# A change to a kernel

A Trainium2 kernel in raw Bass. Each change is traced through the code before it is run; then its result is given, and at the end why.

## The inputs

From the reference program:

~~~python
kernel_name = 'mk_conv_preact_d1_conv_nhwc384_r2_fe2ccc'
_drawn_inputs = setup_inputs
def setup_inputs(seed: int=0):
    np.random.seed(seed)
    _w = jnp.asarray
    def _rec_inputs():
        import jax
        import jax.numpy as jnp
        _gk = jax.random.key(seed)
        x = -0.0001204 + 0.9999 * jax.random.normal(jax.random.fold_in(_gk, 1), (8, 56, 88, 192), jnp.float32)
        return x
    x = _rec_inputs()
    def _L0_conv_setup():
        import jax, jax.numpy as jnp
        import numpy as np
        WH, WW = (7, 11)
        NUM_HEADS = 8
        key = jax.random.key(seed)
        ks = jax.random.split(key, 5)
        B, H, W, C = (8, 56, 88, 192)
        x = jax.random.normal(ks[0], (B, H, W, C), dtype=jnp.float32)
        s = 1.0 / np.sqrt(C)
        qkv_w = jax.random.normal(ks[1], (C, 3 * C), dtype=jnp.float32) * s
        qkv_b = jax.random.normal(ks[2], (3 * C,), dtype=jnp.float32) * 0.02
        proj_w = jax.random.normal(ks[3], (C, C), dtype=jnp.float32) * s
        proj_b = jax.random.normal(ks[4], (C,), dtype=jnp.float32) * 0.02
        return {'x': x, 'qkv_w': qkv_w, 'qkv_b': qkv_b, 'proj_w': proj_w, 'proj_b': proj_b}
    _L0_conv_all = _L0_conv_setup()
    _L0_conv_in = {k: v for k, v in _L0_conv_all.items() if k in ('qkv_w', 'qkv_b', 'proj_w', 'proj_b')}
    del _L0_conv_all
    return {'x': x, 'L0_conv_qkv_w': _L0_conv_in['qkv_w'], 'L0_conv_qkv_b': _L0_conv_in['qkv_b'], 'L0_conv_proj_w': _L0_conv_in['proj_w'], 'L0_conv_proj_b': _L0_conv_in['proj_b']}
def setup_inputs(seed=0):
    import zlib
    import numpy as np
    out = dict(_drawn_inputs(seed))
    spreads = {}
    factors = {'L0_conv_qkv_b': 2.72, 'L0_conv_proj_b': 2.989}
    for name, (base, spread) in spreads.items():
        noise = np.random.default_rng([zlib.crc32(name.encode()), seed]).standard_normal(out[name].shape)
        drawn = base * np.exp(spread * noise) if base else spread * noise
        out[name] = jnp.asarray(drawn.astype(out[name].dtype))
    for name, factor in factors.items():
        out[name] = (out[name] * factor).astype(out[name].dtype)
    return out
~~~

## The kernel

This version passes the check below. Parts that the changes do not touch are left out, as marked.

~~~python
import math
from contextlib import ExitStack
import concourse.bass as bass
from concourse import mybir
F32 = mybir.dt.float32
F32R = mybir.dt.float32r
F16 = mybir.dt.float16
ALU = mybir.AluOpType
ACT = mybir.ActivationFunctionType
AXIS = mybir.AxisListType
RMAX = bass.bass_isa.ReduceOp.max
BATCH, HEIGHT, WIDTH, CH = 8, 56, 88, 192
WIN_H, WIN_W = 7, 11
TOK = WIN_H * WIN_W
TOKE = TOK + 1
HEADS, HD = 8, 24
GROUPS, GCH = 32, 6
EPS = 1e-5
NWC = WIDTH // WIN_W
STRIPS = 2
ROWS = STRIPS * WIN_H
PART = ROWS * NWC
BLOCKS = BATCH * HEIGHT // ROWS
BLOCKS_IMG = HEIGHT // ROWS
WINS = STRIPS * NWC
PAIRS = WINS // 2
N_PAIRS = BLOCKS * PAIRS
TILES = WIN_W
COLS = WINS * TOK
CA, CB = 128, CH - 128
ROW_G, NG, NJ = 32, 4, 2
AUG = HD + 1
STEP_TILES = [(0, 2), (2, 2), (4, 2), (6, 1), (7, 1), (8, 1), (9, 1), (10, 1)]
BODY = 2
SLOTS = BODY * PAIRS
LAST_IT = BLOCKS // BODY - 1
PREP_LEAD = PAIRS + 2
X_LEAD = PAIRS + 1
O_LAG = 2
P_LAG = PAIRS + O_LAG
Y_LAG = PAIRS - 2
V_BUFS = 4
FULL = 128
PAD = FULL - TOK
AUG_ONE = 32768.0
MARGIN = 4.0
LOG_SHIFT = math.log(64.0)
A_HI, B_BOTH, A_LO = range(3)
def window_attention(nc, x, qkv_w, qkv_b, proj_w, proj_b, out):
    x_blk = x.rearrange("b (s r) (w c) d -> (b s) (r w) (c d)", r=ROWS, c=WIN_W)
    out_blk = out.rearrange("b (s r) (w c) d -> (b s) (r w) (c d)", r=ROWS, c=WIN_W)
    with ExitStack() as ctx:
        def sb(name, shape, dt=F32):
            return ctx.enter_context(nc.sbuf_tensor(name, shape, dt))
        def sem(name):
            return ctx.enter_context(nc.semaphore(name))
        ident = sb("ident", [128, 128])
        ident16 = sb("ident16", [128, 128], F16)
# ... lines 59 to 62 left out
        PARTS = ("hiA", "loA", "hiB", "loB")
        wqk = {k: sb(f"wqk_{k}", [128, 4, NG, ROW_G], F16) for k in PARTS}
        wv = {k: sb(f"wv_{k}", [128, CH], F16) for k in PARTS}
        wp = {k: sb(f"wp_{k}", [128, CH], F16) for k in PARTS}
# ... lines 67 to 69 left out
        bias_out = sb("bias_out", [PART, CH])
        big_parts, big_own, big = sb("big_parts", [128, 4, 3]), sb("big_own", [128, 4]), sb("big", [128, 4])
        big_inv = sb("big_inv", [128, 4])
        exp_scale, out_scale, exp_shift = sb("exp_scale", [128, 1]), sb("out_scale", [128, 1]), sb("exp_shift", [128, 1])
        HALF = 2 * WIN_W
        x_stat = [sb(f"x_stat{h}", [PART, HALF, CH]) for h in range(2)]
        stat6 = sb("stat6", [PART, 2, GROUPS, 6])
        mean_all, var_all = sb("mean_all", [PART, BATCH * GROUPS]), sb("var_all", [PART, BATCH * GROUPS])
        rstd_all, newton = sb("rstd_all", [PART, BATCH * GROUPS]), sb("newton", [PART, BATCH * GROUPS])
        st_dev, st_sq = sb("st_dev", [PART, 2, GROUPS, 2]), sb("st_sq", [PART, 2, GROUPS, 2])
        st_sum = sb("st_sum", [PART, GROUPS])
        x_norm = [sb(f"x_norm{p}", [PART, TILES, CH]) for p in range(2)]
        x_split = [sb(f"x_split{p}", [PART, TILES, 2 * CH], F16) for p in range(2)]
        y_blk = [sb(f"y_blk{p}", [PART, TILES, CH]) for p in range(2)]
        xT = [sb(f"xT{p}", [128, 3, COLS + PAD], F16) for p in range(2)]
        oT = [sb(f"oT{p}", [128, 3, TILES, PART], F16) for p in range(2)]
        def sb_qk(name):
            return sb(name, [128, 4 * TOKE + PAD], F16)
# ... lines 88 to 93 left out
        probs = sb("probs", [TOK, NG * 4 * TOK])
        p_hi = [sb(f"p_hi{p}", [TOK, NG * 4 * TOK + PAD], F16) for p in range(2)]
        p_lo = sb("p_lo", [TOK, NG * 4 * TOK + PAD], F16)
        recip = sb("recip", [TOK, 2 * HEADS, 1])
        o_sb = sb("o_sb", [TOK, 2, CH])
        o_split = sb("o_split", [TOK, 2, 2 * CH], F16)
        ps_s = ctx.enter_context(nc.psum_tensor("ps_s", [128, NG, 512], F32))
        ps_q = ctx.enter_context(nc.psum_tensor("ps_q", [128, 512], F32))
        ps_k = ctx.enter_context(nc.psum_tensor("ps_k", [128, 512], F32))
        ps_a = ctx.enter_context(nc.psum_tensor("ps_a", [128, 512], F32))
        ps_b = ctx.enter_context(nc.psum_tensor("ps_b", [128, 512], F32))
        ps_b16 = ps_b[:, :].bitcast(F16)
        pe_scores, pe_scoresT, pe_max = sem("pe_scores"), sem("pe_scoresT"), sem("pe_max_added")
        pe_q, pe_k, pe_v = sem("pe_q"), sem("pe_k"), sem("pe_v")
        pe_av, pe_oT, pe_proj, pe_xT = sem("pe_av"), sem("pe_oT"), sem("pe_proj"), sem("pe_xT")
        act_q, act_k, act_v, act_exp = sem("act_q"), sem("act_k"), sem("act_v"), sem("act_exp")
        act_o, act_xT = sem("act_o"), sem("act_xT")
        dve_max, dve_q, dve_k, dve_v = sem("dve_max"), sem("dve_q"), sem("dve_k"), sem("dve_v")
        dve_norm, dve_recip = sem("dve_norm"), sem("dve_recip")
        dve_oT, dve_out = sem("dve_oT"), sem("dve_out")
        pool_p, pool_o, pool_x, pool_y = sem("pool_p"), sem("pool_o"), sem("pool_x"), sem("pool_y")
# ... lines 115 to 117 left out
        pool_x_steps, pool_passed = sem("pool_x_steps"), sem("pool_passed")
# ... lines 119 to 125 left out
        def reach(eng, semaphore, count):
            if isinstance(count, int) and count <= 0:
                return
            eng.wait_ge(semaphore, count)
        def exists(index, limit=N_PAIRS):
            return not isinstance(index, int) or 0 <= index < limit
        def parity(s):
            return (s // PAIRS) % 2
        def slots(eng, slot):
            for s in range(-PREP_LEAD, SLOTS):
                slot(0, s)
            with eng.Fori(1, LAST_IT) as it:
                base = eng.snap(it * SLOTS)
                for s in range(SLOTS):
                    slot(base, s)
            for s in range(SLOTS + P_LAG + 1):
                slot(LAST_IT * SLOTS, s)
        def xT_tokens(buf, chunk, c):
            v = xT[buf][:, chunk, 0:COLS].rearrange("p (t w c r) -> p t w c r", t=STRIPS, w=NWC, c=WIN_W)
            return v[:, :, :, c, :]
        def xT_psum(chunk, c):
            at = (3 * c + chunk) * PART
            return ps_b16[:, at:at + PART].rearrange("p (t r w) -> p t w r", t=STRIPS, r=WIN_H)
        def oT_tokens(buf, chunk, pair):
            strip, w = 2 * pair // NWC, 2 * pair % NWC
            v = oT[buf][:, chunk, :, :].rearrange("p c (t r w) -> p t w c r", t=STRIPS, r=WIN_H)
            return v[:, strip, w:w + 2, :, :]
        def oT_psum(chunk):
            at = 2 * chunk * TOKE
            return ps_b16[:, at:at + 2 * TOKE].rearrange("p (w n) -> p w n", w=2)[:, :, 0:TOK]\
                .rearrange("p w (c r) -> p w c r", c=WIN_W)
        def scores(row0=0):
            return ps_s[row0:row0 + TOK, :, 0:4 * TOKE].rearrange("p g (a n) -> p g a n", a=4)[:, :, :, 0:TOK]
        def by_window(t, j):
            return t[:, 2 * j * TOKE:2 * (j + 1) * TOKE].rearrange("p (w n) -> p w n", w=2)[:, :, 0:TOK]
        block = ctx.enter_context(nc.Block())
        @block.sync
        def _(sp):
            sp.dma_start(wA[:, :], qkv_w[0:CA, :]).then_inc(dma_w, 16)
            sp.dma_start(wB[0:CB, :], qkv_w[CA:CH, :]).then_inc(dma_w, 16)
            sp.dma_start(wB[CB:128, :], qkv_w[CA:CH, :]).then_inc(dma_w, 16)
# ... lines 167 to 180 left out
            def load_half(b, h, reads):
                reach(sp, stat_read, reads)
                src = x_blk[bass.ds(b * BLOCKS_IMG + 2 * h, 2), :, :].rearrange("s p f -> p s f")
                sp.dma_start(x_stat[h][:, :, :].rearrange("p (s c) d -> p s (c d)", s=2), src)\
                    .then_inc(dma_stat[h], 16)
# ... lines 186 to 191 left out
            def load_x(c, par, count):
                reach(sp, pool_x, count)
                sp.dma_start(x_norm[par][:, :, :].rearrange("p c d -> p (c d)"), x_blk[c, :, :])\
                    .then_inc(dma_x[par], 16)
            def store_y(c, par, rows_done):
                reach(sp, dve_out, rows_done)
                sp.dma_start(out_blk[c, :, :], y_blk[par][:, :, :].rearrange("p c d -> p (c d)"))\
                    .then_inc(dma_out[par], 16)
            def load_y(c, par, stored):
                reach(sp, dma_out[par], stored)
                sp.dma_start(y_blk[par][:, :, :].rearrange("p c d -> p (c d)"), x_blk[c, :, :])\
                    .then_inc(dma_y[par], 16)
            def step(base, blk, c):
                now = base + blk * PAIRS
                par = blk % 2
                if exists(now + 2 * PAIRS):
                    load_x(c + 2, par, now + PAIRS)
                if exists(now - 2 * PAIRS):
                    store_y(c - 2, par, now - PAIRS)
                if exists(now):
                    load_y(c, par, base + (blk // 2) * 16)
# ... lines 213 to 224 left out
        def _(pool):
            nc.gpsimd.memset(ident[:, :], 0.0).then_inc(pool_const, 1)
            nc.gpsimd.memset(b_qk[:, :], 0.0).then_inc(pool_const, 1)
            nc.gpsimd.memset(zeros[:, :], 0.0).then_inc(pool_const, 1)
            nc.gpsimd.memset(aug[:, 0:2], 0.0).then_inc(pool_const, 1)
            nc.gpsimd.memset(aug[:, 2:4], AUG_ONE).then_inc(pool_const, 1)
            nc.gpsimd.memset(ones[:, :], 1.0).then_inc(pool_const, 1)
            pool.wait_ge(pool_const, 6)
            nc.gpsimd.affine_select(out=ident[:, :], in_=ident[:, :], compare_op=ALU.not_equal, fill=1.0,
                                    base=0, pattern=[[-1, 128]], channel_multiplier=1).then_inc(pool_const, 1)
            pool.wait_ge(weights_big, 1)
            nc.gpsimd.partition_all_reduce(big[:, :], big_own[:, :], 128, RMAX).then_inc(weights_big, 1)
            pool.wait_ge(stats_done, 1)
            pool.wait_ge(setup_done, 1)
            def passed(semaphore, count):
                reach(pool, semaphore, count)
                pool.sem_inc(pool_passed, 1)
            def of_group(table, b, n):
                row = table[:, bass.ds(b * GROUPS, GROUPS)]
                return row.unsqueeze(1).unsqueeze(3).broadcast_to([PART, n, GROUPS, GCH])
            def prepare_x(step, s, b):
                buf = parity(s)
                t0, n = STEP_TILES[s % PAIRS]
                x3, xs = x_norm[buf][:, t0:t0 + n, :], x_split[buf][:, t0:t0 + n, :]
                x4 = x3.rearrange("p c (g k) -> p c g k", k=GCH)
                nc.gpsimd.tensor_tensor(x4, x4, of_group(mean_all, b, n), ALU.subtract).then_inc(pool_x_steps, 1)
                passed(pool_x_steps, step * 3 + 1)
                nc.gpsimd.tensor_tensor(x4, x4, of_group(rstd_all, b, n), ALU.mult).then_inc(pool_x_steps, 1)
                passed(pool_x_steps, step * 3 + 2)
                nc.gpsimd.tensor_copy(xs[:, :, 0:CH], x3).then_inc(pool_x_steps, 1)
                reach(pool, pool_x_steps, step * 3 + 3)
                nc.gpsimd.tensor_tensor(xs[:, :, CH:2 * CA], x3[:, :, CA:CH], xs[:, :, CA:CH], ALU.subtract)
                nc.gpsimd.tensor_tensor(xs[:, :, 2 * CA:3 * CA], x3[:, :, 0:CA], xs[:, :, 0:CA], ALU.subtract)\
                    .then_inc(pool_x, 1)
            def slot(base, s, b_next):
                i = base + s
                if exists(i - O_LAG):
                    reach(pool, act_o, i - O_LAG + 1)
                    nc.gpsimd.tensor_tensor(o_split[:, :, CH:2 * CA], o_sb[:, :, CA:CH], o_split[:, :, CA:CH],
                                            ALU.subtract)
                    nc.gpsimd.tensor_tensor(o_split[:, :, 2 * CA:3 * CA], o_sb[:, :, 0:CA], o_split[:, :, 0:CA],
                                            ALU.subtract).then_inc(pool_o, 1)
                if exists(i - 1):
                    reach(pool, act_exp, i)
                    reach(pool, pe_av, i - 1)
                    nc.gpsimd.tensor_tensor(p_lo[:, 0:16 * TOK], probs[:, :], p_hi[(s - 1) % 2][:, 0:16 * TOK],
                                            ALU.subtract).then_inc(pool_p, 1)
                ahead = (s + PREP_LEAD) // PAIRS
                if exists(i + PREP_LEAD) and (s + PREP_LEAD) % PAIRS == 0:
                    reach(pool, dma_x[ahead % 2], base + 16 * (ahead // 2) + 16)
                    passed(pe_xT, i + PREP_LEAD - PAIRS)
                if exists(i - Y_LAG):
                    r = s - Y_LAG
                    t0, n = STEP_TILES[r % PAIRS]
                    buf = parity(r)
                    if r % PAIRS == 0:
                        reach(pool, dma_y[buf], base + (r // SLOTS) * 16 + 16)
                    y = y_blk[buf][:, t0:t0 + n, :]
                    bias = bias_out[:, :].unsqueeze(1).broadcast_to([PART, n, CH])
                    nc.gpsimd.tensor_tensor(y, y, bias, ALU.add).then_inc(pool_y, 1)
                if exists(i + PREP_LEAD):
                    prepare_x(i + PREP_LEAD, s + PREP_LEAD, b_next(ahead))
            for s in range(-PREP_LEAD, SLOTS):
# ... lines 288 to 293 left out
            for s in range(SLOTS + P_LAG + 1):
                slot(LAST_IT * SLOTS, s, lambda ahead: BATCH - 1)
        @block.scalar
        def _(act):
            act.wait_ge(dve_stat, 2 * BATCH + 1)
            nc.scalar.activation(rstd_all[:, :], var_all[:, :], ACT.Sqrt).then_inc(act_sqrt, 1)
            act.wait_ge(setup_done, 1)
            def slot(base, s):
                i = base + s
                if exists(i - O_LAG):
                    reach(act, dve_norm, i - O_LAG + 1)
                    reach(act, pe_oT, i - O_LAG)
                    nc.scalar.activation(o_split[:, :, 0:CH], o_sb[:, :, :], ACT.Copy).then_inc(act_o, 1)
                if exists(i + 1):
                    k_now, v_now = (s + 1) % 2, (s + 1) % V_BUFS
                    reach(act, pe_v, i + 2)
                    nc.scalar.activation(v_hi[v_now][:, :, 0:HD],
                                         ps_a[0:TOK, 0:2 * CH].rearrange("p (h d) -> p h d", d=HD),
                                         ACT.Copy).then_inc(act_v, 1)
                    reach(act, pe_k, i + 2)
                    for j in range(NJ):
                        last = nc.scalar.activation(by_window(k_hi[k_now], j), by_window(ps_k, j),
                                                    ACT.Identity, bias=b_qk[:, 2 + j:3 + j])
                    last.then_inc(act_k, 1)
                if exists(i + X_LEAD):
                    reach(act, pe_xT, i + X_LEAD + 1)
                    t0, n = STEP_TILES[(s + X_LEAD) % PAIRS]
                    for c in range(n):
                        for chunk in range(3):
                            last = nc.scalar.activation(xT_tokens(parity(s + X_LEAD), chunk, t0 + c),
                                                        xT_psum(chunk, c), ACT.Copy)
                    last.then_inc(act_xT, 1)
                if exists(i):
                    reach(act, pe_scoresT, i + 1)
                    reach(act, pool_p, i)
                    for dst in (probs[:, :], p_hi[s % 2][:, 0:16 * TOK]):
                        last = nc.scalar.activation(dst.rearrange("p (g a n) -> p g a n", g=NG, a=4), scores(),
                                                    ACT.Exp, bias=exp_shift[0:TOK, :], scale=exp_scale[0:TOK, :])
                    last.then_inc(act_exp, 1)
                if exists(i + 1):
                    reach(act, pe_q, i + 2)
                    for j in range(NJ):
                        last = nc.scalar.activation(by_window(q_hi, j), by_window(ps_q, j),
                                                    ACT.Identity, bias=b_qk[:, j:j + 1])
                    last.then_inc(act_q, 1)
            slots(act, slot)
        @block.vector
        def _(dve):
            chained = [0]
            def link(instruction):
                chained[0] += 1
                instruction.then_inc(setup_chain, 1)
                dve.wait_ge(setup_chain, chained[0])
            tt, ts = nc.vector.tensor_tensor, nc.vector.tensor_scalar
            for k in PARTS:
# ... lines 349 to 364 left out
            def magnitude(kind, n, t):
                return nc.vector.tensor_reduce(big_parts[:, kind, n:n + 1], t, AXIS.X, ALU.max,
                                               apply_absolute_value=True)
# ... lines 368 to 398 left out
            def spread(t):
                return t[:, :, :, :].rearrange("p a g e -> p (a g) e")[:, :, 0:HD]
            def heads(w):
                return w[:, 0:2 * CH].rearrange("p (h d) -> p h d", d=HD)
# ... lines 403 to 416 left out
            STEPS = 6
            def stats_of(b):
                done = [0]
                def step(instruction):
                    done[0] += 1
                    instruction.then_inc(stats_chain, 1)
                    dve.wait_ge(stats_chain, b * STEPS + done[0])
# ... lines 424 to 441 left out
            def stat_sum_view():
                return ps_b[0:PART, 0:4 * GROUPS].rearrange("p (h g e) -> p g h e", h=2, g=GROUPS)
            with dve.Fori(0, BATCH) as b:
                stats_of(b)
            nc.vector.nop().then_inc(dve_stat, 1)
            dve.wait_ge(act_sqrt, 1)
            link(nc.vector.reciprocal(rstd_all[:, :], rstd_all[:, :]))
            link(tt(newton[:, :], rstd_all[:, :], rstd_all[:, :], ALU.mult))
            link(tt(newton[:, :], newton[:, :], var_all[:, :], ALU.mult))
            link(ts(newton[:, :], newton[:, :], -0.5, 1.5, ALU.mult, ALU.add))
            tt(rstd_all[:, :], rstd_all[:, :], newton[:, :], ALU.mult).then_inc(stats_done, 1)
            nc.vector.nop().then_inc(setup_done, 1)
            def lo_part(dst, psum, hi, bias=None):
                if bias is None:
                    return tt(dst, psum, hi, ALU.subtract)
                return nc.vector.scalar_tensor_tensor(out=dst, in0=psum, scalar=bias, in1=hi,
                                                      op0=ALU.add, op1=ALU.subtract)
            def slot(base, s):
                i = base + s
                if exists(i - 1 - P_LAG):
                    r = s - 1 - P_LAG
                    t0, n = STEP_TILES[r % PAIRS]
                    reach(dve, pe_proj, i - P_LAG)
                    reach(dve, pool_y, i - P_LAG)
                    y = y_blk[parity(r)][:, t0:t0 + n, :]
                    nc.vector.scalar_tensor_tensor(
                        out=y, in0=ps_b[0:PART, 0:n * CH].rearrange("p (c d) -> p c d", d=CH),
                        scalar=out_scale[0:PART, :], in1=y, op0=ALU.mult, op1=ALU.add).then_inc(dve_out, 1)
                if exists(i):
                    reach(dve, pe_scores, i + 1)
                    nc.vector.tensor_reduce(neg_max[:, :, :, HD:HD + 1].rearrange("p a g e -> p g (a e)"),
                                            scores(), AXIS.X, ALU.max, negate=True).then_inc(dve_max, 1)
                if exists(i + 1):
                    v_now = (s + 1) % V_BUFS
                    reach(dve, act_v, i + 2)
                    lo_part(v_lo[v_now][:, :, 0:HD], ps_a[0:TOK, 0:2 * CH].rearrange("p (h d) -> p h d", d=HD),
                            v_hi[v_now][:, :, 0:HD]).then_inc(dve_v, 1)
                if exists(i):
                    reach(dve, pe_max, i + 1)
                    for j in range(NJ):
                        last = lo_part(by_window(q_lo, j), by_window(ps_q, j), by_window(q_hi, j), b_qk[:, j:j + 1])
                    last.then_inc(dve_q, 1)
                if exists(i + 1):
                    reach(dve, act_k, i + 2)
                    k_now = (s + 1) % 2
                    for j in range(NJ):
                        last = lo_part(by_window(k_lo[k_now], j), by_window(ps_k, j), by_window(k_hi[k_now], j),
                                       b_qk[:, 2 + j:3 + j])
                    last.then_inc(dve_k, 1)
                if exists(i - O_LAG):
                    o = s - O_LAG
                    reach(dve, pe_oT, i - O_LAG + 1)
                    for chunk in range(3):
                        last = nc.vector.tensor_copy(oT_tokens(parity(o), chunk, o % PAIRS), oT_psum(chunk))
                    last.then_inc(dve_oT, 1)
                if exists(i - 1):
                    reach(dve, pe_av, i)
                    reach(dve, pool_o, i - 1)
                    av = ps_a[0:TOK, 0:2 * HEADS * (HD + 1)].rearrange("p (h e) -> p h e", e=HD + 1)
                    nc.vector.reciprocal(recip[:, :, :], av[:, :, HD:HD + 1]).then_inc(dve_recip, 1)
                    reach(dve, dve_recip, i)
                    tt(o_sb[:, :, :].rearrange("p w (h d) -> p (w h) d", d=HD), av[:, :, 0:HD],
                       recip[:, :, :].broadcast_to([TOK, 2 * HEADS, HD]), ALU.mult).then_inc(dve_norm, 1)
            slots(dve, slot)
        @block.tensor
        def _(pe):
            mm = nc.tensor.matmul
            pe.wait_ge(setup_w, 1)
            mm(ps_a[0:PART, 0:CH], bvA_rep[:, :], pA[:, :], start=True, stop=False)
            mm(ps_a[0:PART, 0:CH], bvB_rep[:, :], pB[0:CB, :], start=False, stop=False)
            mm(ps_a[0:PART, 0:CH], ones[0:1, :], b_proj[:, :], start=False, stop=True).then_inc(pe_bias, 1)
            mean_v = stat6[:, :, :, :].rearrange("p h g (e t) -> p (h g) e t", e=2)[:, :, :, 1]
            with pe.Fori(0, BATCH) as b:
                pe.wait_ge(stat_read, b * 2 + 2)
                mm(ps_b[0:PART, 0:4 * GROUPS].rearrange("p (a e) -> p a e", e=2), ones[0:PART, :], mean_v,
                   start=True, stop=True).then_inc(pe_stat, 1)
                pe.wait_ge(dve_stat, b * 2 + 2)
                mm(ps_b[0:PART, 0:4 * GROUPS], ones[0:PART, :],
# ... lines 520 to 522 left out
            def products(dst, pairs, first=True, closes=True):
                for n, (lhsT, rhs) in enumerate(pairs):
                    last = mm(dst, lhsT, rhs, start=first and n == 0, stop=closes and n == len(pairs) - 1,
                              skip_group_check=True)
                return last
            def chunks(t, w, rows_are_tokens):
                both = ((t[:, A_HI, :], w["hiA"]), (t[:, A_HI, :], w["loA"]), (t[:, A_LO, :], w["hiA"]),
                        (t[:, B_BOTH, :], w["hiB"]), (t[0:CB, B_BOTH, :], w["loB"][0:CB, :]))
                return both if rows_are_tokens else tuple((b, a) for a, b in both)
            def qk_projection(bank, which, s, semaphore):
                at = 2 * (s % PAIRS) * TOK
                tokens = xT[parity(s)][:, :, at:at + 2 * TOK]
                for j in range(NJ):
                    w = {k: wqk[k][:, 2 * which + j, :, :].rearrange("p g e -> p (g e)") for k in PARTS}
                    last = products(by_window(bank, j), chunks(tokens, w, False), first=j == 0)
                last.then_inc(semaphore, 1)
            def rows(g):
                return slice(ROW_G * g, ROW_G * g + AUG)
            def slot(base, s):
# ... lines 542 to 554 left out
                if exists(i + 1):
                    if (s + 1) % PAIRS == 0:
                        reach(pe, act_xT, i + 1 + PAIRS)
# ... lines 558 to 578 left out
                if exists(i + X_LEAD):
                    reach(pe, dve_out, i - 1 - P_LAG + 1)
                    if not exists(i - 1 - P_LAG):
                        reach(pe, act_xT, i + X_LEAD)
                    x_step = s + X_LEAD
                    reach(pe, pool_x, i + X_LEAD + 1)
                    t0, n = STEP_TILES[x_step % PAIRS]
                    for c in range(n):
                        for chunk in range(3):
                            at = (3 * c + chunk) * PART
                            last = nc.tensor.transpose(ps_b16[:, at:at + PART],
                                                       x_split[parity(x_step)][:, t0 + c, chunk * 128:(chunk + 1) * 128],
                                                       ident16[0:PART, 0:PART])
                    last.then_inc(pe_xT, 1)
# ... lines 593 to 602 left out
                if exists(i - O_LAG):
                    reach(pe, pool_o, i - O_LAG + 1)
                    reach(pe, act_xT, min(i + X_LEAD + 1, N_PAIRS) if isinstance(i, int) else i + X_LEAD + 1)
                    if not exists(i + X_LEAD):
                        reach(pe, dve_out, i - 1 - P_LAG + 1)
                    for chunk in range(3):
                        for w in range(2):
                            at = (2 * chunk + w) * TOKE
                            last = nc.tensor.transpose(ps_b16[:, at:at + TOK],
                                                       o_split[:, w, chunk * 128:(chunk + 1) * 128],
                                                       ident16[0:TOK, 0:TOK])
                    last.then_inc(pe_oT, 1)
                if exists(i - 1):
                    reach(pe, pool_p, i)
                    reach(pe, dve_v, (i + 2) if exists(i + 1) else i)
                    v_now = (s - 1) % V_BUFS
                    for w in range(2):
                        for j in range(NJ):
                            for g in range(NG):
                                h, at = HEADS * w + NG * j + g, (4 * g + 2 * w + j) * TOK
                                last = products(ps_a[:, h * (HD + 1):(h + 1) * (HD + 1)], (
                                    (p_hi[(s - 1) % 2][:, at:at + FULL], v_hi[v_now][:, h, :]),
                                    (p_hi[(s - 1) % 2][:, at:at + FULL], v_lo[v_now][:, h, :]),
                                    (p_lo[:, at:at + FULL], v_hi[v_now][:, h, :])))
                    last.then_inc(pe_av, 1)
                if exists(i + 1):
                    reach(pe, dve_q, i + 1)
                    qk_projection(ps_q, 0, s + 1, pe_q)
                if exists(i - P_LAG):
                    reach(pe, dve_oT, min(i - O_LAG + 1, N_PAIRS) if isinstance(i, int) else i - O_LAG + 1)
                    if not exists(i - O_LAG):
                        reach(pe, dve_out, i - P_LAG)
                    r = s - P_LAG
                    t0, n = STEP_TILES[r % PAIRS]
                    for c in range(n):
                        weights = {k: wp[k][:, :] for k in PARTS}
                        last = products(ps_b[0:PART, c * CH:(c + 1) * CH],
                                        chunks(oT[parity(r)][:, :, t0 + c, :], weights, True))
                    last.then_inc(pe_proj, 1)
            slots(pe, slot)
def kernel(x, L0_conv_qkv_w, L0_conv_qkv_b, L0_conv_proj_w, L0_conv_proj_b):
    import numpy as np
    import concourse.bacc as bacc
    from concourse.bass_utils import run_bass_kernel_spmd
    nc = bacc.Bacc("TRN2", target_bir_lowering=False, num_devices=1)
    given = {"x": x, "qkv_w": L0_conv_qkv_w, "qkv_b": L0_conv_qkv_b, "proj_w": L0_conv_proj_w, "proj_b": L0_conv_proj_b}
    arrays = {f"in_{name}": np.ascontiguousarray(a) for name, a in given.items()}
    args = [nc.dram_tensor(name, a.shape, mybir.dt.from_np(a.dtype), kind="ExternalInput").ap()
            for name, a in arrays.items()]
    out = nc.dram_tensor("out", (BATCH, HEIGHT, WIDTH, CH), F32, kind="ExternalOutput").ap()
    window_attention(nc, *args, out)
    result = run_bass_kernel_spmd(nc, [arrays], core_ids=[0])
    return result.results[0]["out"]
~~~

## The check

Each version is built for the chip and then run in the instruction-level simulator with its race detector on. The run must end, and the outputs must be finite and agree with the reference within bounds. A version can fail by a data race, a semaphore race, a deadlock, NaN or inf, wrong values, a read of memory that it has not written, or a refusal by the build. The simulator fills memory that was never written with NaN and refuses most reads of bytes that still belong to an earlier tile. The race detector takes semaphore waits and drains, with what follows from them, as order. Queue order serves between TensorE's matmuls and transposes, except in the row-tile case below; on another engine it does not order a compute instruction's write after an earlier compute instruction's read, whatever the distance. It also counts as data races, when nothing orders them, two engines on one PSUM bank and 32-partition quadrant, reads included; two matmuls from different row tiles of one tiling mode into one bank and quadrant; and two Pool instructions in which different Q7 cores both read or both write the same 16 partitions, the cores being counted from each operand's start partition. A wait on an engine's compute instruction covers its earlier compute instructions. Most reads of SBUF or PSUM bytes last written under another tensor's name are refused, padding included.

## Change 1, to the kernel above

~~~diff
--- before.py
+++ after.py
@@ -34,7 +34,8 @@
 BODY = 2
 SLOTS = BODY * PAIRS
 LAST_IT = BLOCKS // BODY - 1
-PREP_LEAD = PAIRS + 2
+NORM_LEAD = PAIRS + 3
+SPLIT_LEAD = PAIRS + 2
 X_LEAD = PAIRS + 1
 O_LAG = 2
 P_LAG = PAIRS + O_LAG
@@ -107,15 +108,15 @@
         pe_q, pe_k, pe_v = sem("pe_q"), sem("pe_k"), sem("pe_v")
         pe_av, pe_oT, pe_proj, pe_xT = sem("pe_av"), sem("pe_oT"), sem("pe_proj"), sem("pe_xT")
         act_q, act_k, act_v, act_exp = sem("act_q"), sem("act_k"), sem("act_v"), sem("act_exp")
-        act_o, act_xT = sem("act_o"), sem("act_xT")
+        act_p, act_o, act_oT, act_x = sem("act_p"), sem("act_o"), sem("act_oT"), sem("act_x")
         dve_max, dve_q, dve_k, dve_v = sem("dve_max"), sem("dve_q"), sem("dve_k"), sem("dve_v")
         dve_norm, dve_recip = sem("dve_norm"), sem("dve_recip")
-        dve_oT, dve_out = sem("dve_oT"), sem("dve_out")
+        dve_xT, dve_out = sem("dve_xT"), sem("dve_out")
         pool_p, pool_o, pool_x, pool_y = sem("pool_p"), sem("pool_o"), sem("pool_x"), sem("pool_y")
         dma_x = [sem(f"dma_x{p}") for p in range(2)]
         dma_y = [sem(f"dma_y{p}") for p in range(2)]
         dma_out = [sem(f"dma_out{p}") for p in range(2)]
-        pool_x_steps, pool_passed = sem("pool_x_steps"), sem("pool_passed")
+        pool_centred, pool_norm, pool_passed = sem("pool_centred"), sem("pool_norm"), sem("pool_passed")
         dma_w, dma_bqk, dma_stat = sem("dma_w"), sem("dma_bqk"), [sem("dma_stat0"), sem("dma_stat1")]
         pool_const, setup_w = sem("pool_const"), sem("setup_w")
         weights_big = sem("weights_big")
@@ -132,14 +133,17 @@
         def parity(s):
             return (s // PAIRS) % 2
         def slots(eng, slot):
-            for s in range(-PREP_LEAD, SLOTS):
+            for s in range(-NORM_LEAD, SLOTS):
                 slot(0, s)
             with eng.Fori(1, LAST_IT) as it:
                 base = eng.snap(it * SLOTS)
                 for s in range(SLOTS):
                     slot(base, s)
-            for s in range(SLOTS + P_LAG + 1):
+            for s in range(SLOTS + P_LAG):
                 slot(LAST_IT * SLOTS, s)
+        def x_step(bufs, s):
+            t0, n = STEP_TILES[s % PAIRS]
+            return bufs[parity(s)][:, t0:t0 + n, :]
         def xT_tokens(buf, chunk, c):
             v = xT[buf][:, chunk, 0:COLS].rearrange("p (t w c r) -> p t w c r", t=STRIPS, w=NWC, c=WIN_W)
             return v[:, :, :, c, :]
@@ -242,56 +246,50 @@
             def of_group(table, b, n):
                 row = table[:, bass.ds(b * GROUPS, GROUPS)]
                 return row.unsqueeze(1).unsqueeze(3).broadcast_to([PART, n, GROUPS, GCH])
-            def prepare_x(step, s, b):
-                buf = parity(s)
-                t0, n = STEP_TILES[s % PAIRS]
-                x3, xs = x_norm[buf][:, t0:t0 + n, :], x_split[buf][:, t0:t0 + n, :]
-                x4 = x3.rearrange("p c (g k) -> p c g k", k=GCH)
-                nc.gpsimd.tensor_tensor(x4, x4, of_group(mean_all, b, n), ALU.subtract).then_inc(pool_x_steps, 1)
-                passed(pool_x_steps, step * 3 + 1)
-                nc.gpsimd.tensor_tensor(x4, x4, of_group(rstd_all, b, n), ALU.mult).then_inc(pool_x_steps, 1)
-                passed(pool_x_steps, step * 3 + 2)
-                nc.gpsimd.tensor_copy(xs[:, :, 0:CH], x3).then_inc(pool_x_steps, 1)
-                reach(pool, pool_x_steps, step * 3 + 3)
-                nc.gpsimd.tensor_tensor(xs[:, :, CH:2 * CA], x3[:, :, CA:CH], xs[:, :, CA:CH], ALU.subtract)
-                nc.gpsimd.tensor_tensor(xs[:, :, 2 * CA:3 * CA], x3[:, :, 0:CA], xs[:, :, 0:CA], ALU.subtract)\
-                    .then_inc(pool_x, 1)
-            def slot(base, s, b_next):
+            def slot(base, s, image):
                 i = base + s
+                if exists(i - 1):
+                    reach(pool, act_p, i)
+                    reach(pool, pe_av, i - 1)
+                    nc.gpsimd.tensor_tensor(p_lo[:, 0:16 * TOK], probs[:, :], p_hi[(s - 1) % 2][:, 0:16 * TOK],
+                                            ALU.subtract).then_inc(pool_p, 1)
                 if exists(i - O_LAG):
                     reach(pool, act_o, i - O_LAG + 1)
                     nc.gpsimd.tensor_tensor(o_split[:, :, CH:2 * CA], o_sb[:, :, CA:CH], o_split[:, :, CA:CH],
                                             ALU.subtract)
                     nc.gpsimd.tensor_tensor(o_split[:, :, 2 * CA:3 * CA], o_sb[:, :, 0:CA], o_split[:, :, 0:CA],
                                             ALU.subtract).then_inc(pool_o, 1)
-                if exists(i - 1):
-                    reach(pool, act_exp, i)
-                    reach(pool, pe_av, i - 1)
-                    nc.gpsimd.tensor_tensor(p_lo[:, 0:16 * TOK], probs[:, :], p_hi[(s - 1) % 2][:, 0:16 * TOK],
-                                            ALU.subtract).then_inc(pool_p, 1)
-                ahead = (s + PREP_LEAD) // PAIRS
-                if exists(i + PREP_LEAD) and (s + PREP_LEAD) % PAIRS == 0:
+                if exists(i + SPLIT_LEAD):
+                    reach(pool, act_x, i + SPLIT_LEAD + 1)
+                    x3, xs = x_step(x_norm, s + SPLIT_LEAD), x_step(x_split, s + SPLIT_LEAD)
+                    nc.gpsimd.tensor_tensor(xs[:, :, CH:2 * CA], x3[:, :, CA:CH], xs[:, :, CA:CH], ALU.subtract)
+                    nc.gpsimd.tensor_tensor(xs[:, :, 2 * CA:3 * CA], x3[:, :, 0:CA], xs[:, :, 0:CA], ALU.subtract)\
+                        .then_inc(pool_x, 1)
+                ahead = (s + NORM_LEAD) // PAIRS
+                if exists(i + NORM_LEAD) and (s + NORM_LEAD) % PAIRS == 0:
                     reach(pool, dma_x[ahead % 2], base + 16 * (ahead // 2) + 16)
-                    passed(pe_xT, i + PREP_LEAD - PAIRS)
                 if exists(i - Y_LAG):
                     r = s - Y_LAG
-                    t0, n = STEP_TILES[r % PAIRS]
-                    buf = parity(r)
                     if r % PAIRS == 0:
-                        reach(pool, dma_y[buf], base + (r // SLOTS) * 16 + 16)
-                    y = y_blk[buf][:, t0:t0 + n, :]
-                    bias = bias_out[:, :].unsqueeze(1).broadcast_to([PART, n, CH])
+                        reach(pool, dma_y[parity(r)], base + (r // SLOTS) * 16 + 16)
+                    y = x_step(y_blk, r)
+                    bias = bias_out[:, :].unsqueeze(1).broadcast_to([PART, STEP_TILES[r % PAIRS][1], CH])
                     nc.gpsimd.tensor_tensor(y, y, bias, ALU.add).then_inc(pool_y, 1)
-                if exists(i + PREP_LEAD):
-                    prepare_x(i + PREP_LEAD, s + PREP_LEAD, b_next(ahead))
-            for s in range(-PREP_LEAD, SLOTS):
+                if exists(i + NORM_LEAD):
+                    n = STEP_TILES[(s + NORM_LEAD) % PAIRS][1]
+                    x4 = x_step(x_norm, s + NORM_LEAD).rearrange("p c (g k) -> p c g k", k=GCH)
+                    b = image(ahead)
+                    nc.gpsimd.tensor_tensor(x4, x4, of_group(mean_all, b, n), ALU.subtract).then_inc(pool_centred, 1)
+                    passed(pool_centred, i + NORM_LEAD + 1)
+                    nc.gpsimd.tensor_tensor(x4, x4, of_group(rstd_all, b, n), ALU.mult).then_inc(pool_norm, 1)
+            for s in range(-NORM_LEAD, SLOTS):
                 slot(0, s, lambda ahead: ahead // BLOCKS_IMG)
             with pool.Fori(1, LAST_IT) as it:
                 base = pool.snap(it * SLOTS)
                 b_now, b_after = pool.snap(it // 2), pool.snap((it + 1) // 2)
                 for s in range(SLOTS):
                     slot(base, s, lambda ahead: b_now if ahead < BODY else b_after)
-            for s in range(SLOTS + P_LAG + 1):
+            for s in range(SLOTS + P_LAG):
                 slot(LAST_IT * SLOTS, s, lambda ahead: BATCH - 1)
         @block.scalar
         def _(act):
@@ -300,9 +298,14 @@
             act.wait_ge(setup_done, 1)
             def slot(base, s):
                 i = base + s
+                if exists(i - O_LAG - 1):
+                    o = s - O_LAG - 1
+                    reach(act, pe_oT, i - O_LAG)
+                    for chunk in range(3):
+                        last = nc.scalar.activation(oT_tokens(parity(o), chunk, o % PAIRS), oT_psum(chunk), ACT.Copy)
+                    last.then_inc(act_oT, 1)
                 if exists(i - O_LAG):
                     reach(act, dve_norm, i - O_LAG + 1)
-                    reach(act, pe_oT, i - O_LAG)
                     nc.scalar.activation(o_split[:, :, 0:CH], o_sb[:, :, :], ACT.Copy).then_inc(act_o, 1)
                 if exists(i + 1):
                     k_now, v_now = (s + 1) % 2, (s + 1) % V_BUFS
@@ -315,27 +318,27 @@
                         last = nc.scalar.activation(by_window(k_hi[k_now], j), by_window(ps_k, j),
                                                     ACT.Identity, bias=b_qk[:, 2 + j:3 + j])
                     last.then_inc(act_k, 1)
-                if exists(i + X_LEAD):
-                    reach(act, pe_xT, i + X_LEAD + 1)
-                    t0, n = STEP_TILES[(s + X_LEAD) % PAIRS]
-                    for c in range(n):
-                        for chunk in range(3):
-                            last = nc.scalar.activation(xT_tokens(parity(s + X_LEAD), chunk, t0 + c),
-                                                        xT_psum(chunk, c), ACT.Copy)
-                    last.then_inc(act_xT, 1)
                 if exists(i):
                     reach(act, pe_scoresT, i + 1)
                     reach(act, pool_p, i)
-                    for dst in (probs[:, :], p_hi[s % 2][:, 0:16 * TOK]):
-                        last = nc.scalar.activation(dst.rearrange("p (g a n) -> p g a n", g=NG, a=4), scores(),
-                                                    ACT.Exp, bias=exp_shift[0:TOK, :], scale=exp_scale[0:TOK, :])
-                    last.then_inc(act_exp, 1)
+                    nc.scalar.activation(probs[:, :].rearrange("p (g a n) -> p g a n", g=NG, a=4), scores(),
+                                         ACT.Exp, bias=exp_shift[0:TOK, :], scale=exp_scale[0:TOK, :])\
+                        .then_inc(act_exp, 1)
                 if exists(i + 1):
                     reach(act, pe_q, i + 2)
                     for j in range(NJ):
                         last = nc.scalar.activation(by_window(q_hi, j), by_window(ps_q, j),
                                                     ACT.Identity, bias=b_qk[:, j:j + 1])
                     last.then_inc(act_q, 1)
+                if exists(i):
+                    reach(act, act_exp, i + 1)
+                    reach(act, pe_av, i - 1)
+                    nc.scalar.activation(p_hi[s % 2][:, 0:16 * TOK], probs[:, :], ACT.Copy).then_inc(act_p, 1)
+                if exists(i + NORM_LEAD):
+                    reach(act, pool_norm, i + NORM_LEAD + 1)
+                    x_s = s + NORM_LEAD
+                    nc.scalar.activation(x_step(x_split, x_s)[:, :, 0:CH], x_step(x_norm, x_s), ACT.Copy)\
+                        .then_inc(act_x, 1)
             slots(act, slot)
         @block.vector
         def _(dve):
@@ -458,15 +461,6 @@
                                                       op0=ALU.add, op1=ALU.subtract)
             def slot(base, s):
                 i = base + s
-                if exists(i - 1 - P_LAG):
-                    r = s - 1 - P_LAG
-                    t0, n = STEP_TILES[r % PAIRS]
-                    reach(dve, pe_proj, i - P_LAG)
-                    reach(dve, pool_y, i - P_LAG)
-                    y = y_blk[parity(r)][:, t0:t0 + n, :]
-                    nc.vector.scalar_tensor_tensor(
-                        out=y, in0=ps_b[0:PART, 0:n * CH].rearrange("p (c d) -> p c d", d=CH),
-                        scalar=out_scale[0:PART, :], in1=y, op0=ALU.mult, op1=ALU.add).then_inc(dve_out, 1)
                 if exists(i):
                     reach(dve, pe_scores, i + 1)
                     nc.vector.tensor_reduce(neg_max[:, :, :, HD:HD + 1].rearrange("p a g e -> p g (a e)"),
@@ -481,6 +475,14 @@
                     for j in range(NJ):
                         last = lo_part(by_window(q_lo, j), by_window(ps_q, j), by_window(q_hi, j), b_qk[:, j:j + 1])
                     last.then_inc(dve_q, 1)
+                if exists(i - P_LAG):
+                    r = s - P_LAG
+                    reach(dve, pe_proj, i - P_LAG + 1)
+                    reach(dve, pool_y, i - P_LAG + 1)
+                    y = x_step(y_blk, r)
+                    nc.vector.scalar_tensor_tensor(
+                        out=y, in0=ps_b[0:PART, 0:STEP_TILES[r % PAIRS][1] * CH].rearrange("p (c d) -> p c d", d=CH),
+                        scalar=out_scale[0:PART, :], in1=y, op0=ALU.mult, op1=ALU.add).then_inc(dve_out, 1)
                 if exists(i + 1):
                     reach(dve, act_k, i + 2)
                     k_now = (s + 1) % 2
@@ -488,12 +490,14 @@
                         last = lo_part(by_window(k_lo[k_now], j), by_window(ps_k, j), by_window(k_hi[k_now], j),
                                        b_qk[:, 2 + j:3 + j])
                     last.then_inc(dve_k, 1)
-                if exists(i - O_LAG):
-                    o = s - O_LAG
-                    reach(dve, pe_oT, i - O_LAG + 1)
-                    for chunk in range(3):
-                        last = nc.vector.tensor_copy(oT_tokens(parity(o), chunk, o % PAIRS), oT_psum(chunk))
-                    last.then_inc(dve_oT, 1)
+                if exists(i + X_LEAD):
+                    reach(dve, pe_xT, i + X_LEAD + 1)
+                    t0, n = STEP_TILES[(s + X_LEAD) % PAIRS]
+                    for c in range(n):
+                        for chunk in range(3):
+                            last = nc.vector.tensor_copy(xT_tokens(parity(s + X_LEAD), chunk, t0 + c),
+                                                         xT_psum(chunk, c))
+                    last.then_inc(dve_xT, 1)
                 if exists(i - 1):
                     reach(dve, pe_av, i)
                     reach(dve, pool_o, i - 1)
@@ -554,7 +558,7 @@
                     last.then_inc(pe_scores, 1)
                 if exists(i + 1):
                     if (s + 1) % PAIRS == 0:
-                        reach(pe, act_xT, i + 1 + PAIRS)
+                        reach(pe, dve_xT, i + 1 + PAIRS)
                     reach(pe, dve_norm, i - 1)
                     if not exists(i - 2):
                         reach(pe, dve_v, i + 1)
@@ -576,20 +580,18 @@
                                       neg_max[:, 2 * w + j, :, :].rearrange("p g e -> p (g e)"), ident_aug[:, :],
                                       start=False, stop=True, skip_group_check=True)
                     last.then_inc(pe_max, 1)
-                if exists(i + X_LEAD):
-                    reach(pe, dve_out, i - 1 - P_LAG + 1)
-                    if not exists(i - 1 - P_LAG):
-                        reach(pe, act_xT, i + X_LEAD)
-                    x_step = s + X_LEAD
-                    reach(pe, pool_x, i + X_LEAD + 1)
-                    t0, n = STEP_TILES[x_step % PAIRS]
+                if exists(i - P_LAG):
+                    if exists(i - O_LAG - 1):
+                        reach(pe, act_oT, i - O_LAG)
+                    else:
+                        reach(pe, dve_out, i - P_LAG)
+                    r = s - P_LAG
+                    t0, n = STEP_TILES[r % PAIRS]
                     for c in range(n):
-                        for chunk in range(3):
-                            at = (3 * c + chunk) * PART
-                            last = nc.tensor.transpose(ps_b16[:, at:at + PART],
-                                                       x_split[parity(x_step)][:, t0 + c, chunk * 128:(chunk + 1) * 128],
-                                                       ident16[0:PART, 0:PART])
-                    last.then_inc(pe_xT, 1)
+                        weights = {k: wp[k][:, :] for k in PARTS}
+                        last = products(ps_b[0:PART, c * CH:(c + 1) * CH],
+                                        chunks(oT[parity(r)][:, :, t0 + c, :], weights, True))
+                    last.then_inc(pe_proj, 1)
                 if exists(i):
                     reach(pe, dve_q, i + 1)
                     for w in range(2):
@@ -600,21 +602,30 @@
                                     last = mm(ps_s[:, g, at:at + TOK], k[rows(g), a:a + FULL], q[rows(g), a:a + TOK],
                                               start=n == 0, stop=n == 2)
                     last.then_inc(pe_scoresT, 1)
-                if exists(i - O_LAG):
-                    reach(pe, pool_o, i - O_LAG + 1)
-                    reach(pe, act_xT, min(i + X_LEAD + 1, N_PAIRS) if isinstance(i, int) else i + X_LEAD + 1)
-                    if not exists(i + X_LEAD):
-                        reach(pe, dve_out, i - 1 - P_LAG + 1)
-                    for chunk in range(3):
-                        for w in range(2):
-                            at = (2 * chunk + w) * TOKE
-                            last = nc.tensor.transpose(ps_b16[:, at:at + TOK],
-                                                       o_split[:, w, chunk * 128:(chunk + 1) * 128],
-                                                       ident16[0:TOK, 0:TOK])
-                    last.then_inc(pe_oT, 1)
+                if exists(i + X_LEAD):
+                    reach(pe, dve_out, i - P_LAG + 1)
+                    if not exists(i - P_LAG):
+                        reach(pe, act_oT, i - O_LAG)
+                        reach(pe, dve_xT, i + X_LEAD)
+                    x_s = s + X_LEAD
+                    reach(pe, pool_x, i + X_LEAD + 1)
+                    t0, n = STEP_TILES[x_s % PAIRS]
+                    for c in range(n):
+                        for chunk in range(3):
+                            at = (3 * c + chunk) * PART
+                            last = nc.tensor.transpose(ps_b16[:, at:at + PART],
+                                                       x_split[parity(x_s)][:, t0 + c, chunk * 128:(chunk + 1) * 128],
+                                                       ident16[0:PART, 0:PART])
+                    last.then_inc(pe_xT, 1)
+                if exists(i + 1):
+                    reach(pe, dve_q, i + 1)
+                    qk_projection(ps_q, 0, s + 1, pe_q)
                 if exists(i - 1):
                     reach(pe, pool_p, i)
-                    reach(pe, dve_v, (i + 2) if exists(i + 1) else i)
+                    if exists(i + 1):
+                        reach(pe, dve_v, i + 2)
+                    else:
+                        reach(pe, dve_norm, i - 1)
                     v_now = (s - 1) % V_BUFS
                     for w in range(2):
                         for j in range(NJ):
@@ -625,20 +636,19 @@
                                     (p_hi[(s - 1) % 2][:, at:at + FULL], v_lo[v_now][:, h, :]),
                                     (p_lo[:, at:at + FULL], v_hi[v_now][:, h, :])))
                     last.then_inc(pe_av, 1)
-                if exists(i + 1):
-                    reach(pe, dve_q, i + 1)
-                    qk_projection(ps_q, 0, s + 1, pe_q)
-                if exists(i - P_LAG):
-                    reach(pe, dve_oT, min(i - O_LAG + 1, N_PAIRS) if isinstance(i, int) else i - O_LAG + 1)
-                    if not exists(i - O_LAG):
-                        reach(pe, dve_out, i - P_LAG)
-                    r = s - P_LAG
-                    t0, n = STEP_TILES[r % PAIRS]
-                    for c in range(n):
-                        weights = {k: wp[k][:, :] for k in PARTS}
-                        last = products(ps_b[0:PART, c * CH:(c + 1) * CH],
-                                        chunks(oT[parity(r)][:, :, t0 + c, :], weights, True))
-                    last.then_inc(pe_proj, 1)
+                if exists(i - O_LAG):
+                    reach(pe, pool_o, i - O_LAG + 1)
+                    if exists(i + X_LEAD):
+                        reach(pe, dve_xT, i + X_LEAD + 1)
+                    else:
+                        reach(pe, dve_out, i - P_LAG + 1)
+                    for chunk in range(3):
+                        for w in range(2):
+                            at = (2 * chunk + w) * TOKE
+                            last = nc.tensor.transpose(ps_b16[:, at:at + TOK],
+                                                       o_split[:, w, chunk * 128:(chunk + 1) * 128],
+                                                       ident16[0:TOK, 0:TOK])
+                    last.then_inc(pe_oT, 1)
             slots(pe, slot)
 def kernel(x, L0_conv_qkv_w, L0_conv_qkv_b, L0_conv_proj_w, L0_conv_proj_b):
     import numpy as np
~~~

### Trace

1. Hunks in order.
 - Constants: `PREP_LEAD` (10) becomes `NORM_LEAD` 11 and `SPLIT_LEAD` 10.
 - Semaphores: `act_xT`, `dve_oT` and `pool_x_steps` go. `act_p`, `act_oT`, `act_x`, `dve_xT`, `pool_centred` and `pool_norm` come.
 - `slots`: starts at -11, tail ends at slot 25; helper `x_step`.
 - Pool: `p_lo` moves before the `o_split` lows. `x_split` lows come at lead 10, normalising of `x_norm` at lead 11. The wait on `pe_xT` goes.
 - Act: takes the `oT` evacuation from `ps_b`, writes `p_hi` as a copy of `probs`, writes the `x_split` high half, loses the `xT` evacuation.
 - DVE: `y_blk` update moves to lag 10 in the same slot; takes the `xT` evacuation, loses `oT`.
 - PE: `ps_b` order becomes projection, x transposes, o transposes. The q projection moves before AV.

2. Left out: the start of PE's slot (scores, most of the k and v projections), `stats_of`, the setup and part of the sync loop. Nothing below guesses at them.

3. Ranges. `PAIRS`=8, `SLOTS`=16, `BLOCKS`=32, `LAST_IT`=15, `N_PAIRS`=256. The loop has `it` 1..14, so i runs 16..239; the largest lead reaches 250 and `P_LAG` reaches 6, all real indices. The tail has i 240..265, and 265-10=255, so the last projection runs. Old tail slot 266 served the later `dve_out`, which now sits in the slot of its projection. The range agrees.

4. Image and load counts at lead 11. In the loop `ahead` is 1..3. For s=5 it is 2: `dma_x[0] >= base + 32`, the count of block 2it+2. Image (2it+2)//4 equals (it+1)//2, and (2it+1)//4 equals it//2. The tail has s<=4, `ahead`=1, image 7. These agree.

5. Can a load overwrite `x_norm` under Act's new read? `load_x(c + 2, par, now + PAIRS)` waits on `pool_x`. Pool raised it after `reach(pool, act_x, i + SPLIT_LEAD + 1)`, and Act raised `act_x` on the copy that read those bytes. The chain closes it.

6. Normalising. The in-place multiply follows `passed(pool_centred, i + NORM_LEAD + 1)`: slot -11 asks for 1, right after the first increment. Act asks `pool_norm` >= 1, then Pool at slot -10 asks `act_x` >= 1. Step 0 is complete before its lows, and PE at slot -9 asks `pool_x` >= 1.

7. Does the removed `pe_xT` wait expose `x_split`? At slot i Act writes step i+11, over step i-5 of the same parity, which PE transposed in slot i-14. The first such overwrite is i=5. Earlier in that slot Act met `reach(act, pe_scoresT, i + 1)`, a PE instruction of slot i, after those transposes. A wait on an engine's compute instruction covers its earlier compute instructions. Pool's lows follow `act_x`. Closed on both halves.

8. `probs` and `p_hi`. The copy reads what the same engine just wrote, with `reach(act, act_exp, i + 1)` between. `p_hi[s % 2]` held pair i-2; `reach(act, pe_av, i - 1)` covers its last PE reader, and `pool_p` >= i covers Pool. The next Exp overwrites `probs` after the copy's read. Queue order does not serve there, but Pool waits `act_p` before the `p_lo` whose `pool_p` Act waits for. Values are the same fp32 exponentials rounded to fp16. `act_exp` now fires after the only Act read of `ps_s`, so its meaning for that bank still holds.

9. `ps_b`, steady slot i.
 - Projection waits `act_oT` >= i-2, so the transposes of step i-3 from the previous slot are evacuated.
 - x transposes wait `dve_out` >= i-9, this slot's projection.
 - o transposes wait `dve_xT` >= i+10, this slot's x step.
 Every reader is therefore done before the next writer, and Act and DVE never hold the bank together.

10. `ps_b` at the ends. At i=-9..9 there is no projection; x transposes wait `act_oT` >= i-2 and `dve_xT` >= i+9, the two previous uses. At i=247..257 no x step exists and o transposes wait `dve_out` >= i-9. At i=258 the projection waits `act_oT` >= 256; at i=259..265 it waits `dve_out` >= i-10, the preceding projection. All closed.

11. `oT` data. Projection of block b starts at slot 8b+10 and its wait is `act_oT` >= 8b+8, the whole block. Overwriting: Act starts block b+2 in slot 8b+19, after `pe_oT` of step 8b+16, issued in PE slot 8b+18; the last projection of b was in slot 8b+17. Ordered.

12. `xT` data. At slot i with (s+1)%8==0, PE asks `dve_xT` >= i+9: at i=-1 that is 8, steps 0..7 of slots -9..-2. Overwriting starts with step 8B at slot 8B-9; the last reader, pair 8B-9, was projected in slot 8B-10, before the `pe_xT` DVE waits for. The earlier q projection keeps this, and it still waits `dve_q` >= i+1 for `ps_q`. Act's `q_hi` waits `pe_q`, which follows scoresT on PE.

13. `o_split` and `ps_a`. The `pe_oT` wait moved into the block above Act's high write, under `exists(i - 3)`; at i=2 there is no older step. Pool's lows follow `act_o`. AV normally waits `dve_v` >= i+2; at i=255 and 256 it waits `dve_norm` >= 254 and 255, the previous AV. Closed.

14. Is there a cycle? Act slot i needs PE's and DVE's slot i-1, then PE's v, k. Its Exp needs Pool's `p_lo` of slot i, which needs `act_p` = i from Act slot i-1. Pool's `act_o` = i-1 comes early in Act slot i; its `act_x` = i+11 comes from Act slot i-1. Act's last wait, `pool_norm` = i+12, is Pool slot i. PE's `pool_x` = i+10 is Pool slot i-1. DVE does out before xT, as PE does projection before x transposes. The sync queue needs `dve_out` >= now-8, met at slot now+1, before Pool needs `dma_y` at now+6. No printed wait points forward.

15. Operands. The `oT` and `xT` copies use four-dim patterns, fp16 out of PSUM into SBUF; the Trainium skill's PSUM page allows any read dtype at element alignment for both engines. Pool touches only SBUF. The DVE update has one PSUM tensor input. SBUF does not grow.

16. Weighing: no fault found on printed lines. The riskiest new access is Act's `x_split` write without `pe_xT`, closed by `reach(act, pe_scoresT, i + 1)`. What remains is in unprinted lines. The forecast is a pass.

Verdict before the run: it passes the check (chance of passing: 88 in 100).

### Result

The version passed the check.

## Why change 1 passed

A near version failed with a data race:

~~~text
PsumBankConflict: PSUM bank conflict (core 0): PE WRITE(ps_a) and the earlier DVE READ(ps_a) both use PSUM bank 6, partitions 0-31, and nothing orders them: the earlier instruction is DVE instruction #3992 and engine PE is only synchronized with DVE instructions through #3990.
Prior Instruction I-3491 : DVE TensorTensor wait:S[dve_recip]>=255 out=[dt.float32@o_sb_set:[[384, 77], [1, 384]]] in=[dt.float32@ps_a_set:[[512, 77], [25, 16], [1, 24]], dt.float32@recip_set:[[16, 77], [1, 16], [0, 24]]] op=AluOpType.mult  update:S[dve_norm]++1
[cut]
~~~

From that version to this one:

~~~diff
--- before.py
+++ after.py
@@ -623,5 +623,8 @@
                 if exists(i - 1):
                     reach(pe, pool_p, i)
-                    reach(pe, dve_v, (i + 2) if exists(i + 1) else i)
+                    if exists(i + 1):
+                        reach(pe, dve_v, i + 2)
+                    else:
+                        reach(pe, dve_norm, i - 1)
                     v_now = (s - 1) % V_BUFS
                     for w in range(2):
~~~

The easiest break is `ps_a` at the tail, because the change takes away the order that used to protect it. In the kernel before the change, PE's slot ran the o transposes, with `reach(pe, pool_o, i - O_LAG + 1)`, ahead of AV. At i=256 that asked `pool_o` >= 255, which follows `act_o` and so `dve_norm` 255. Pool's `p_lo` also came after its `act_o` wait. Now the o transposes follow AV and `p_lo` precedes the `o_split` lows, so neither wait covers the last DVE read.

In the near version the AV wait at i=256 was `dve_v` >= 256, which DVE reaches in slot 254, before the multiply of slot 255. The message's DVE read waits `dve_recip` >= 255, so it is the multiply of DVE slot 255. The PE instruction is cut from the message; likely it is the AV of slot 256, the next printed write of `ps_a`.

Here `reach(pe, dve_norm, i - 1)` asks 255 and closes it. While i + 1 exists, `dve_v` >= i+2 comes in DVE slot i, after slot i-1's multiply.

The deciding rule is in the PSUM skill page and the message: two engines on one bank and quadrant must be ordered. The pass shows only the simulator's order; no chip was run.

The trace in hindsight. The forecast was right. Step 13 decided it: "at i=255 and 256 it waits `dve_norm` >= 254 and 255, the previous AV", which is the wait the near version lacked at 256. It did not say which old waits had covered this and went with the reordering. The other counts recompute from the printed lines, among them the tail's last slot 265, `dve_xT` >= 8 at i=-1 and `act_oT` >= 256 at i=258. Step 8's remark that the meaning of `act_exp` "for that bank still holds" rests on left-out PE lines. The pass settles that doubt and the cycle question of step 14 for this simulated run.

To carry over. When work is reordered inside a software-pipelined slot, check each PSUM bank's next writer in the drain slots, where a steady-state wait may count an increment that came before the last read. List which moved wait used to cover that read.
